# A change to a kernel

A Trainium2 kernel in raw Bass. Each change is traced through the code before it is run; then its result is given, and at the end why.

## The inputs

From the reference program:

~~~python
kernel_name = 'mk_gnn_resnorm_d2_gnn_r8_50bbb3'
~~~

The reference program's inputs, by name, type and shape:

~~~text
x: float32 [1250, 512]
src: int32 [20000]
dst: int32 [20000]
edge_attr_512: float32 [20000, 512]
L0_gnn_gate_W: float32 [512, 4]
L0_gnn_gate_b: float32 [4]
L0_gnn_Wl: float32 [4, 2, 512, 512]
L0_gnn_bl: float32 [4, 2, 512]
L0_gnn_Wr: float32 [4, 2, 512, 512]
L1_gnn_path_coeffs: float32 [64]
L1_gnn_path_indices: int32 [64, 3]
~~~

## The kernel

This version passes the check below. Parts that the changes do not touch are left out, as marked.

~~~python
import concourse.bass as bass
from concourse import mybir
from contextlib import ExitStack
from itertools import count
F32 = mybir.dt.float32
F32R = mybir.dt.float32r
BF16 = mybir.dt.bfloat16
FP16 = mybir.dt.float16
I32 = mybir.dt.int32
ALU = mybir.AluOpType
ACT = mybir.ActivationFunctionType
AX = mybir.AxisListType
P = 128
N = 1250
NT = (N + P - 1) // P
NP = NT * P
LAST = N - (NT - 1) * P
D = 512
KT = D // P
NE = 4
E = 20000
EP = 125
ET = E // EP
SEG, EXT, PATHS = 16, 32, 64
BLK = 4
# ... lines 26 to 31 stand in the diff
SPANS = [(0, 4), (4, 4), (8, 2)]
EPS = 1e-5
EXACT = 2048.0
ZV = 6
class Chain:
    def __init__(self, eng, sem):
        self.eng, self.sem, self.n = eng, sem, 0
    def __call__(self, ins):
# ... lines 40 to 58 stand in the diff
def experts_block(nc, top, dram, keep):
    ctx = ExitStack()
    with ctx:
        def sb(name, shape, dt=F32):
# ... lines 63 to 68 stand in the diff
        ATR = AT[:, :, :].bitcast(F32R)
        AGX = sb("AGX", [P, KT, NP])
        HH = sb("HH", [P, NT, D], F32R)
        HL = sb("HL", [P, NT, D], F32R)
        H1T = sb("H1T", [P, KT, 4 * P])
        AG1 = sb("AG1", [P, KT, 4 * P])
        W = sb("W", [P, 2, KT, D])
        WL, WR = W[:, 0, :, :], W[:, 1, :, :]
        BB = sb("BB", [P, 2, D])
        INV = sb("INV", [P, NP])
        T1 = sb("T1", [P, 2, D])
        T2 = sb("T2", [P, 2, D])
        GW = sb("GW", [P, KT, NE])
        GB = sb("GB", [P, NE])
        GL = sb("GL", [P, NT, NE])
        RANK = sb("RANK", [P, NT, NE])
        GM = sb("GM", [P, NT])
        GX = sb("GX", [P, NT])
        STATS = sb("STATS", [P, NT, 6])
        MV = sb("MV", [P, NT, 2])
        RSTD = sb("RSTD", [P, NT])
        wbytes = W[:, :, :, :].rearrange("p a k d -> p (a k d)")
        ohs = wbytes.bitcast(BF16)[:, NP:NP + BLK * NP].rearrange("p (b n) -> p b n", b=BLK)
        ohd = H1T[:, :, :].rearrange("p t d -> p (t d)").bitcast(BF16)[:, 0:BLK * P].rearrange("p (b n) -> p b n", b=BLK)
        iota16 = wbytes.bitcast(FP16)[:, 0:NP]
        iota32 = AGX[:, 0, :].bitcast(I32)
        ge = AGX[:, 1:3, :].rearrange("p t d -> p (t d)").bitcast(BF16)[0:EP, 0:(NT + 1) * ET].rearrange("p (w k) -> p w k", w=NT + 1)
        ind = AGX[:, 3, :].bitcast(BF16)[0:EP, 0:NT * ET].rearrange("p (w k) -> p w k", w=NT)
        deg = T1[:, :, :]
        ones16 = sb("ones16", [P, P], BF16)
        zero16 = sb("zero16", [P, P], BF16)
        ident = sb("ident", [P, P])
        identr = sb("identr", [P, P], F32R)
# ... lines 102 to 114 stand in the diff
        ranges_ready = sem("ranges_ready")
# ... lines 116 to 122 stand in the diff
        relu_done, y_added = sem("relu_done"), sem("y_added")
        var_ready, std_ready, mid_ready, mid_stored = sem("var_ready"), sem("std_ready"), sem("mid_ready"), sem("mid_stored")
        chain_v, chain_p = sem("chain_v"), sem("chain_p")
        block = ctx.enter_context(nc.Block())
# ... lines 127 to 133 stand in the diff
            sp.dma_start(X[0:LAST, NT - 1, :], dram["x"][(NT - 1) * P:N, :]).then_inc(x_loaded, 16)
# ... lines 135 to 152 stand in the diff
            nc.gpsimd.memset(X[:, NT - 1, :], 0.0).then_inc(x_zeroed, 1)
            nc.gpsimd.iota(iota32, [[1, NP]], base=0, channel_multiplier=0).then_inc(iota_i, 1)
            nc.gpsimd.memset(ones16[:, :], 1.0)
            nc.gpsimd.memset(zero16[:, :], 0.0)
# ... lines 157 to 162 stand in the diff
                    pool.wait_ge(relu_done, e * (2 * NT) + NT + t + 3)
                    nc.gpsimd.tensor_tensor(X[:, t, :], X[:, t, :], T2[:, t % 2, :], ALU.add).then_inc(y_added, 1)
        @block.scalar
        def _(act):
            n = 0
# ... lines 168 to 188 stand in the diff
                    act.wait_ge(y_added, e * NT + t + 1)
                    nc.scalar.activation(T2[:, t % 2, :], T1[:, t % 2, :], ACT.Relu, scale=keep["gates"][:, bass.ds(e * NT + t, 1)]).then_inc(relu_done, 1)
                for t in range(NT):
                    act.wait_ge(dense_read, e * (2 * NT) + t + 3)
                    nc.scalar.activation(HH[:, t, :], T1[:, t % 2, :], ACT.Relu).then_inc(relu_done, 1)
                for t0, nt in SPANS:
                    for t in range(t0, t0 + nt):
                        act.wait_ge(tr_ps, e * NT + len(SPANS) * KT + t + 1)
# ... lines 197 to 211 stand in the diff
            nc.vector.tensor_tensor(ind, ge[:, 0:NT, :], ge[:, 1:NT + 1, :], ALU.subtract).then_inc(ind_ready, 1)
            dve.wait_ge(iota_i, 1)
            dve.wait_ge(consts, 1)
            nc.vector.tensor_copy(identr[:, :], ident[:, :])
            step(nc.vector.tensor_copy(iota16, iota32))
            dve.wait_ge(counts_ps, 1)
            step(nc.vector.tensor_scalar(cnt.rearrange("p w k -> p (w k)").rearrange("p (b n) -> p b n", b=4), ps[0:1, 4:8, 0:400], 1.0, None, ALU.min))
            step(nc.vector.tensor_copy(keep["present"][:, :, :], cnt))
            asc, bp, gp, s3, m1 = sc[:, 0:64], sc[:, 64:64 + NT * NB], sc[:, 500:500 + NT * NG], sc[:, 720:720 + NT * NB], sc[:, 1130:1150]
# ... lines 221 to 224 left out
            def first_and_end(flags, size, n, lo, hi):
# ... lines 226 to 229 left out
                step(nc.vector.tensor_reduce(r, s, AX.X, ALU.max))
                step(nc.vector.tensor_scalar(r, r, -1.0, 100.0, ALU.mult, ALU.add))
                step(nc.vector.tensor_scalar(r, r, float(size - 1), None, ALU.min))
                step(nc.vector.tensor_copy(lo, r))
                step(nc.vector.tensor_scalar(r, r, 1.0, None, ALU.add))
                step(nc.vector.tensor_scalar(q[:, 0:size], asc[:, 0:size], 1.0, None, ALU.add))
                step(nc.vector.tensor_tensor(s, flags, q[:, 0:size].unsqueeze(1).broadcast_to([1, n, size]), ALU.mult))
                step(nc.vector.tensor_reduce(m2[:, 0:n], s, AX.X, ALU.max))
                step(nc.vector.tensor_tensor(r, r, m2[:, 0:n], ALU.max))
                step(nc.vector.tensor_copy(hi, r))
            iotas, m2 = sc[:, 1160:1210], sc[:, 1220:1240]
# ... lines 241 to 266 stand in the diff
                lo = dve.value_load(blocks[0:1, 0, bass.ds(w, 1)], min_val=0, max_val=NB - 1)
                hi = dve.value_load(blocks[0:1, 1, bass.ds(w, 1)], min_val=1, max_val=NB)
                with dve.Fori(lo, hi) as b:
# ... lines 270 to 276 stand in the diff
            step(nc.vector.tensor_reduce(maxdeg[:, :], degf, AX.X, ALU.max))
            nc.vector.tensor_scalar(large[:, :], maxdeg[:, :], EXACT, None, ALU.is_gt).then_inc(large_ready, 1)
            step(nc.vector.tensor_scalar(INV[:, :], degf, 1.0, None, ALU.max))
            step(nc.vector.reciprocal(INV[:, :], INV[:, :]))
            step(nc.vector.tensor_scalar(degf, degf, 1.0, None, ALU.min))
            step(nc.vector.tensor_tensor(INV[:, :], INV[:, :], degf, ALU.mult))
            n = 0
            for t0, nt in SPANS:
                for k in range(KT):
# ... lines 286 to 293 stand in the diff
                    if t == 0:
                        dve.wait_ge(bias_loaded, e * 32 + 16 * (l + 1))
                    dve.wait_ge(relu_done, e * (2 * NT) + l * NT + t + 1)
                    nc.vector.tensor_tensor(T1[:, t % 2, :], ps[:, t % 2, :], BB[:, l, :], ALU.add).then_inc(dense_read, 1)
                def low(t):
                    dve.wait_ge(relu_done, e * (2 * NT) + t + 3)
                    nc.vector.scalar_tensor_tensor(HL[:, t, :], T1[:, t % 2, :], 0.0, HH[:, t, :].bitcast(F32), ALU.max, ALU.subtract).then_inc(low_ready, 1)
                    dve.wait_ge(low_ready, e * NT + t + 2)
# ... lines 302 to 306 left out
                n = 0
                for t0, nt in SPANS:
                    for k in range(KT):
                        dve.wait_ge(agg_ps, (e + 1) * (len(SPANS) * KT) + n + 1)
                        nc.vector.tensor_tensor(AG1[:, k, 0:nt * P], ps[:, 4 + n % 4, 0:nt * P], INV[:, t0 * P:(t0 + nt) * P], ALU.mult).then_inc(agg_read, 1)
# ... lines 312 to 319 stand in the diff
            pe.wait_ge(ind_ready, 1)
            for b in range(4):
                mm = nc.tensor.matmul(ps[0:1, 4 + b, 0:400], ones16[0:EP, 0:1], ind.rearrange("p w k -> p (w k)")[:, b * 400:(b + 1) * 400], start=True, stop=True)
            mm.then_inc(counts_ps, 1)
            pe.wait_ge(x_loaded, 32)
            n = 0
            for t0, nt in SPANS:
                for k in range(KT):
                    if n >= 2:
                        pe.wait_ge(tr_read, n - 1)
                    for t in range(nt):
                        mm = nc.tensor.transpose(ps[:, 2 + n % 2, t * P:(t + 1) * P], X[:, t0 + t, k * P:(k + 1) * P], ident[:, :])
                    mm.then_inc(tr_ps, 1)
                    n += 1
            pe.wait_ge(tr_read, n)
            pe.wait_ge(gate_loaded, 48)
            for t in range(NT):
                for k in range(KT):
                    mm = nc.tensor.matmul(ps[:, 3, t * NE:(t + 1) * NE], XT[:, k, t * P:(t + 1) * P], GW[:, k, :], start=(k == 0), stop=(k == KT - 1))
            mm.then_inc(gate_ps, 1)
            pe.wait_ge(ranges_ready, 1)
            pe.sem_inc(oh_free, BLK)
            done = pe.alloc_register("oh_blocks_pe")
            pe.reg_mov(done, 0)
            with pe.Fori(0, NT) as w:
                lo = pe.value_load(blocks[0:1, 0, bass.ds(w, 1)], min_val=0, max_val=NB - 1)
                hi = pe.value_load(blocks[0:1, 1, bass.ds(w, 1)], min_val=1, max_val=NB)
                pe.wait_ge(window_read, w + 1)
                for b, width in enumerate((4 * P, 4 * P, 3 * P)):
                    nc.tensor.matmul(ps[:, b, 0:width], zero16[:, :], iota16[:, 0:width].bitcast(BF16), start=True, stop=False)
                with pe.Fori(lo, hi) as blk:
                    at = pe.snap(done, min_val=0, max_val=NT * NB)
                    for j in range(BLK):
                        pe.wait_ge(oh_ready, at * BLK + j + 1)
                        for s in range(NT):
                            nc.tensor.matmul(ps[:, s // 4, (s % 4) * P:(s % 4 + 1) * P], ohs[0:EP, j, s * P:(s + 1) * P], ohd[0:EP, j, :], start=False, stop=False, skip_group_check=True)
                        nc.tensor.matmul(ps[:, 2, 2 * P:3 * P], ones16[0:EP, :], ohd[0:EP, j, :], start=False, stop=False, skip_group_check=True).then_inc(oh_free, 1)
                    pe.reg_add(done, done, 1)
                for b, width in enumerate((4 * P, 4 * P, 3 * P)):
# ... lines 359 to 364 stand in the diff
                for s in range(NT):
                    for part in (HH, HL):
                        mm = nc.tensor.matmul(ps[:, bank, 0:nt * P], part[:, s, k * P:(k + 1) * P].bitcast(dt), counts[:, s, t0 * P:(t0 + nt) * P], start=(s == 0 and part is HH), stop=(s == NT - 1 and part is HL))
                mm.then_inc(agg_ps, 1)
            def aggregate(t0, nt, n, before):
                for k in range(KT):
                    before(n + k)
                    with pe.If(beyond < 1):
                        sum_rows(k, 4 + (n + k) % 4, t0, nt, ATR, F32R)
                    with pe.If(beyond > 0):
                        sum_rows(k, 4 + (n + k) % 4, t0, nt, AT, F32)
            pe.wait_ge(low_ready, 1)
            n = 0
            for t0, nt in SPANS:
                aggregate(t0, nt, n, lambda m: pe.wait_ge(agg_read, m - 3) if m >= 4 else None)
                n += KT
            pe.wait_ge(agg_read, n)
            with pe.Fori(0, NE) as e:
                def transposed(t):
                    pe.wait_ge(tr_read, e * NT + len(SPANS) * KT + t - 1)
                    for k in range(KT):
                        for part in (HH, HL):
# ... lines 387 to 400 stand in the diff
                n = 0
                for t0, nt in SPANS:
                    aggregate(t0, nt, n, lambda m: pe.wait_ge(agg_read, (e + 1) * (len(SPANS) * KT) + m - 3))
                    n += KT
                    for t in range(t0, t0 + nt):
                        transposed(t)
                    pe.wait_ge(agg_read, (e + 1) * (len(SPANS) * KT) + n)
                    pe.wait_ge(tr_read, e * NT + len(SPANS) * KT + t0 + nt)
                    for t in range(t0, t0 + nt):
                        dense(1, t, AG1, H1T, t - t0, t - t0)
def messages_block(nc, top, dram, keep):
    ctx = ExitStack()
    with ctx:
        def sb(name, shape, dt=F32):
            return ctx.enter_context(nc.sbuf_tensor(name, shape, dt))
        def sem(name):
            return ctx.enter_context(nc.semaphore(name))
# ... lines 418 to 420 left out
        PR = sb("PR", [P, 2, G, CW])
        DIF = sb("DIF", [P, 2, G, P], FP16)
        SQ = sb("SQ", [P, G, P])
        S = sb("S", [P, 2, G, P])
        IDX = sb("IDX", [P, 2, G], I32)
        iota_i = sb("iota_i", [P, P], I32)
        iota_f = sb("iota_f", [P, P])
        wbase = sb("wbase", [P, NT])
        zero16 = sb("zero16b", [P, P], BF16)
        zrow16 = sb("zrow16b", [P, CW], BF16)
# ... lines 431 to 442 stand in the diff
        sq_done = sem("sq_done")
        onehot_ready, sums_ps, sums_read = sem("onehot_ready"), sem("sums_ps"), sem("sums_read")
        res_loaded, var_ready, std_ready, out_ready, out_stored = sem("res_loaded"), sem("var_readyb"), sem("std_readyb"), sem("out_ready"), sem("out_stored")
        chain_v = sem("chain_vb")
        block = ctx.enter_context(nc.Block())
        def windows_of(eng, regs, g):
            eng.load(regs, keep["windows"][0:1, bass.ds(g, 1), :].rearrange("p a k -> p (a k)"))
        def bounds(eng, regs):
            return eng.snap(regs[0], min_val=0, max_val=NT - 1), eng.snap(regs[1], min_val=1, max_val=NT)
        def groups(eng, body):
            with eng.Fori(0, NG // 2) as turn:
                for half in range(2):
                    body(turn * 2 + half, half, turn)
        @block.sync
        def _(sp):
            def load(g, half, turn):
                sp.wait_ge(products_ready, (g + 1) * NC)
                sp.dma_start(X2[0:EP, half, :, :], dram["edge_attr"][bass.ds(g * (G * EP), G * EP), :].rearrange("(g p) d -> p g d", p=EP)).then_inc(x2_loaded[half], 16)
# ... lines 461 to 493 stand in the diff
            for w in range(NT):
                nc.vector.memset(wbase[:, w:w + 1], float(w * P))
            nc.vector.memset(zero16[:, :], 0.0)
            step(nc.vector.memset(zrow16[:, :], 0.0))
            nc.vector.memset(SUM[:, 0:ZV, :], 0.0).then_inc(sum_zeroed, 1)
            for credit in (dif_used, sums_ps, sums_read):
                dve.sem_inc(credit, 2)
            dve.sem_inc(products_ready, 2 * NC)
            dve.sem_inc(zeroed, 1)
# ... lines 503 to 511 left out
            def add_sums(c):
                lo, hi = bounds(dve, span)
                with dve.Fori(lo, hi) as w:
                    at = dve.snap(pairs, min_val=0, max_val=NT * NG * NC)
                    dve.wait_ge(sums_ps, at + 3)
                    acc = SUM[:, bass.ds(w, 1), c * CW:(c + 1) * CW]
                    nc.vector.tensor_tensor(acc, acc, ps[:, bass.ds((w % 2) * NC + c, 1), :], ALU.add).then_inc(sums_read, 1)
# ... lines 519 to 526 stand in the diff
                if half == 0:
                    paths[0] = load_paths(0)
                for c in range(NC):
                    off = paths[0]
                    if c == 0:
                        dve.wait_ge(x1_loaded[half], turn * (16 * G) + 16 * G)
                        dve.wait_ge(x2_loaded[half], turn * 16 + 16)
                    for j in range(PC):
                        ins = nc.vector.tensor_tensor(PR[0:EP, c % 2, :, j * EXT:(j + 1) * EXT], X1[0:EP, half, :, bass.ds(off[j], EXT)], X2[0:EP, half, :, bass.ds(off[PC + j], EXT)], ALU.mult)
                    ins.then_inc(products_ready, 1)
# ... lines 537 to 544 left out
                    else:
# ... lines 546 to 548 left out
                        with dve.If(turn < 1):
                            dve.wait_ge(sum_zeroed, 2)
                            dve.sem_inc(waited_v, 1)
                        next_windows()
            groups(dve, products)
            add_sums(NC - 1)
            dve.wait_ge(res_loaded, 16)
            for c in range(PATHS // (2 * PC)):
                regs = [dve.alloc_register(f"seg_off{c}_{i}") for i in range(2 * PC)]
                dve.load(regs, keep["path"][0:1, 2 * PATHS + c * 2 * PC:2 * PATHS + (c + 1) * 2 * PC])
                off = [dve.snap(r, True, min_val=0, max_val=D - EXT) for r in regs]
                for j in range(2 * PC):
# ... lines 561 to 567 stand in the diff
            span = [act.alloc_register(f"span_a{i}") for i in range(2)]
            act.reg_mov(made, 0)
            act.sem_inc(onehot_ready, 1)
            act.wait_ge(zeroed, 1)
            def onehots(g, half, turn):
# ... lines 573 to 591 stand in the diff
            pairs = pe.alloc_register("pairs_t")
            span = [pe.alloc_register(f"span_t{i}") for i in range(2)]
            flags = [pe.alloc_register(f"here{j}") for j in range(G)]
            pe.reg_mov(pairs, 0)
            def sums(g, half, turn):
                windows_of(pe, span, g)
                lo, hi = bounds(pe, span)
                for c in range(NC):
                    with pe.Fori(lo, hi) as w:
                        pe.wait_ge(products_ready, (g + 2) * NC + c + 1)
                        at = pe.snap(pairs, min_val=0, max_val=NT * NG * NC)
                        pe.wait_ge(onehot_ready, at + 2)
                        pe.wait_ge(sums_read, at + 1)
                        bank = ps[:, bass.ds((w % 2) * NC + c, 1), :].rearrange("p a n -> p (a n)")
                        pe.load(flags, keep["present"][0:1, bass.ds(w, 1), bass.ds(g * G, G)].rearrange("p a k -> p (a k)"))
                        here = [pe.snap(r, min_val=0, max_val=1) for r in flags]
                        nc.tensor.matmul(bank, zero16[0:EP, :], zrow16[0:EP, :], start=True, stop=True)
                        for slot in range(2):
# ... lines 610 to 616 stand in the diff
def gnn_kernel(nc, x, srcT, dstT, edge_attr, gate_W, gate_b, Wl, bl, Wr, coeffs, paths, out):
    ctx = ExitStack()
    with ctx:
        x_mid = nc.dram_tensor("x_mid", (NP, D), F32, kind="Internal").ap()
# ... lines 621 to 627 stand in the diff
            keep[name] = ctx.enter_context(nc.sbuf_tensor(name + "_kept", shape, dt))
        experts_block(nc, ctx, dram, keep)
        messages_block(nc, ctx, dram, keep)
def kernel(x, src, dst, edge_attr_512, L0_gnn_gate_W, L0_gnn_gate_b, L0_gnn_Wl, L0_gnn_bl, L0_gnn_Wr,
           L1_gnn_path_coeffs, L1_gnn_path_indices):
    import numpy as np
# ... lines 634 to 639 stand in the diff
        "dstT": c(np.asarray(dst).reshape(ET, EP).T),
        "edge_attr": c(edge_attr_512),
# ... lines 642 to 648 stand in the diff
    out = nc.dram_tensor("out_dram", (N, D), F32, kind="ExternalOutput").ap()
    gnn_kernel(nc, *args, out)
    r = run_bass_kernel_spmd(nc, [{f"in_{k}": a for k, a in arrays.items()}], core_ids=[0])
    return r.results[0]["out_dram"]
~~~

## The check

Each version is built for the chip and then run in the instruction-level simulator with its race detector on. The run must end, and the outputs must be finite and agree with the reference within bounds. A version can fail by a data race, a semaphore race, a deadlock, NaN or inf, wrong values, a read of memory that it has not written, or a refusal by the build. The simulator fills memory that was never written with NaN and refuses most reads of bytes that still belong to an earlier tile.

## Change 1, to the kernel above

~~~diff
--- before.py
+++ after.py
@@ -26,6 +26,7 @@
 NB = ET // BLK
 G = 8
 NG = ET // G
+SPLIT = 2
 PC = 16
 NC = PATHS // PC
 CW = PC * EXT
@@ -40,19 +41,19 @@
         self.n += 1
         ins.then_inc(self.sem, 1)
         self.eng.wait_ge(self.sem, self.n)
-def bcast(ap, shape):
-    return ap.broadcast_to(shape)
-def normalize(nc, step, rows, stats, mv, rstd, act_sem, dve_sem, act_at, dve_at, dve, out):
-    for t in range(NT):
+def normalize(nc, dve, step, rows, out, t0, nt, scratch, var_ready, std_ready, turn):
+    stats, mv, rstd = scratch
+    here = rstd[:, t0:t0 + nt]
+    for t in range(t0, t0 + nt):
         nc.vector.bn_stats(stats[:, t, :], rows[:, t, :])
-    step(nc.vector.memset(rstd[:, 0:1], 0.0))
-    for t in range(NT):
+    step(nc.vector.memset(here, 0.0))
+    for t in range(t0, t0 + nt):
         nc.vector.bn_aggr(mv[:, t, :], stats[:, t, :])
-    step(nc.vector.memset(rstd[:, 0:1], 0.0))
-    nc.vector.tensor_scalar(rstd[:, :], mv[:, :, 1], EPS, None, ALU.add).then_inc(dve_sem, 1)
-    dve.wait_ge(act_sem, act_at)
-    step(nc.vector.reciprocal(rstd[:, :], rstd[:, :]))
-    for t in range(NT):
+    step(nc.vector.memset(here, 0.0))
+    nc.vector.tensor_scalar(here, mv[:, t0:t0 + nt, 1], EPS, None, ALU.add).then_inc(var_ready, 1)
+    dve.wait_ge(std_ready, turn + 1)
+    step(nc.vector.reciprocal(here, here))
+    for t in range(t0, t0 + nt):
         ins = nc.vector.tensor_scalar(out[:, t, :], rows[:, t, :], mv[:, t, 0:1], rstd[:, t:t + 1],
                                       ALU.subtract, ALU.mult)
     return ins
@@ -63,6 +64,8 @@
             return ctx.enter_context(nc.sbuf_tensor(name, shape, dt))
         def sem(name):
             return ctx.enter_context(nc.semaphore(name))
+        dst = sb("dst", [EP, ET], I32)
+        srcF = sb("srcF", [EP, ET])
         X = sb("X", [P, NT, D])
         XT = sb("XT", [P, KT, NP])
         AT = sb("AT", [P, NT, NP])
@@ -102,13 +105,14 @@
         maxdeg = sb("maxdeg", [P, 1])
         large = sb("large", [P, 1], I32)
         MID = XT[:, :, :].rearrange("p k n -> p (k n)").rearrange("p (t d) -> p t d", d=D)
-        cnt = XT[0:1, 0:2, :].rearrange("p t d -> p (t d)")[:, 0:NT * ET].rearrange("p (w k) -> p w k", w=NT)
-        sc = XT[0:1, 2:3, :].rearrange("p t d -> p (t d)")
+        cnt = H1T[0:1, :, :].rearrange("p t d -> p (t d)")[:, BLK * P // 2:BLK * P // 2 + NT * ET].rearrange("p (w k) -> p w k", w=NT)
+        sc = AG1[0:1, :, :].rearrange("p t d -> p (t d)")
         degf = AG1[:, :, :].rearrange("p t d -> p (t d)")[:, 0:NP]
         blocks = sb("blocks", [1, 2, NT], I32)
         ps = ctx.enter_context(nc.psum_tensor("ps", [P, 8, D], F32))
         x_loaded, idx_loaded, gate_loaded = sem("x_loaded"), sem("idx_loaded"), sem("gate_loaded")
-        weights_loaded, bias_loaded = sem("weights_loaded"), sem("bias_loaded")
+        left_loaded, right_loaded, bias_loaded = sem("left_loaded"), sem("right_loaded"), sem("bias_loaded")
+        left_used, right_used = sem("left_used"), sem("right_used")
         x_zeroed, consts, iota_i = sem("x_zeroed"), sem("consts"), sem("iota_i")
         iota_h, ind_ready, counts_ps = sem("iota_h"), sem("ind_ready"), sem("counts_ps")
         counts_read = sem("counts_read")
@@ -116,7 +120,7 @@
         oh_ready, oh_free = sem("oh_ready"), sem("oh_free")
         window_ps, window_read = sem("window_ps"), sem("window_read")
         tr_ps, tr_read = sem("tr_ps"), sem("tr_read")
-        gate_ps, gate_sub, gate_exp, gates_ready = sem("gate_ps"), sem("gate_sub"), sem("gate_exp"), sem("gates_ready")
+        gate_ps, gate_sub, gate_exp = sem("gate_ps"), sem("gate_sub"), sem("gate_exp")
         high_ready, low_ready, large_ready = sem("high_ready"), sem("low_ready"), sem("large_ready")
         agg_ps, agg_read = sem("agg_ps"), sem("agg_read")
         dense_ps, dense_read = sem("dense_ps"), sem("dense_read")
@@ -127,7 +131,7 @@
         @block.sync
         def _(sp):
             sp.dma_start(keep["src"][:, :], dram["srcT"]).then_inc(idx_loaded, 16)
-            sp.dma_start(keep["dst"][:, :], dram["dstT"]).then_inc(idx_loaded, 16)
+            sp.dma_start(dst[:, :], dram["dstT"]).then_inc(idx_loaded, 16)
             sp.dma_start(keep["path"][:, :], dram["paths"].rearrange("(a n) -> a n", a=1)).then_inc(idx_loaded, 16)
             sp.dma_start(X[:, 0:NT - 1, :], dram["x"][0:(NT - 1) * P, :].rearrange("(t p) d -> p t d", p=P)).then_inc(x_loaded, 16)
             sp.wait_ge(x_zeroed, 1)
@@ -135,18 +139,17 @@
             sp.dma_start(GW[:, :, :], dram["gate_W"].rearrange("(k p) e -> p k e", p=P)).then_inc(gate_loaded, 16)
             sp.dma_start(GB[:, :], dram["gate_b"].partition_broadcast(P)).then_inc(gate_loaded, 16)
             sp.dma_start(keep["coef"][:, :], dram["coeffs"].partition_broadcast(P)).then_inc(gate_loaded, 16)
-            sp.wait_ge(window_ps, NT)
             with sp.Fori(0, NE) as e:
                 for l in range(2):
-                    sp.wait_ge(dense_read, e * (2 * NT) + l * NT + 2)
-                    wl = dram["Wl"][bass.ds(e, 1), l, :, :].rearrange("e (k p) o -> p (e k) o", p=P)
-                    wr = dram["Wr"][bass.ds(e, 1), l, :, :].rearrange("e (k p) o -> p (e k) o", p=P)
-                    sp.dma_start(WL[:, :, :], wl).then_inc(weights_loaded, 16)
-                    sp.dma_start(WR[:, :, :], wr).then_inc(weights_loaded, 16)
+                    sp.wait_ge(left_used, e * 2 + l + 1)
+                    sp.dma_start(WL[:, :, :], dram["Wl"][bass.ds(e, 1), l, :, :].rearrange("e (k p) o -> p (e k) o", p=P)).then_inc(left_loaded, 16)
+                    sp.wait_ge(right_used, e * 2 + l + 1)
+                    sp.dma_start(WR[:, :, :], dram["Wr"][bass.ds(e, 1), l, :, :].rearrange("e (k p) o -> p (e k) o", p=P)).then_inc(right_loaded, 16)
                     sp.dma_start(BB[:, l, :], dram["bl"][bass.ds(e, 1), l, :].rearrange("e d -> (e d)").partition_broadcast(P)).then_inc(bias_loaded, 16)
-            sp.wait_ge(mid_ready, 1)
-            sp.dma_start(dram["x_mid"].rearrange("(t p) d -> p t d", p=P), MID).then_inc(mid_stored, 16)
-            sp.wait_ge(mid_stored, 16)
+            for i, (t0, nt) in enumerate(SPANS):
+                sp.wait_ge(mid_ready, i + 1)
+                sp.dma_start(dram["x_mid"][t0 * P:(t0 + nt) * P, :].rearrange("(t p) d -> p t d", p=P), MID[:, t0:t0 + nt, :]).then_inc(mid_stored, 16)
+            sp.wait_ge(mid_stored, 16 * len(SPANS))
         @block.gpsimd
         def _(pool):
             step = Chain(pool, chain_p)
@@ -157,6 +160,9 @@
             step(nc.gpsimd.memset(ident[:, :], 0.0))
             nc.gpsimd.affine_select(out=ident[:, :], in_=ident[:, :], compare_op=ALU.not_equal, fill=1.0,
                                     base=0, pattern=[[-1, P]], channel_multiplier=1).then_inc(consts, 1)
+            pool.wait_ge(x_loaded, 32)
+            pool.wait_ge(high_ready, 1)
+            nc.gpsimd.tensor_tensor(HL[:, :, :], X[:, :, :], HH[:, :, :].bitcast(F32), ALU.subtract).then_inc(low_ready, 1)
             pool.sem_inc(y_added, 2)
             with pool.Fori(0, NE) as e:
                 for t in range(NT):
@@ -168,21 +174,23 @@
             for t0, nt in SPANS:
                 for k in range(KT):
                     act.wait_ge(tr_ps, n + 1)
-                    if (t0, k) == (0, 0):
-                        act.wait_ge(ranges_ready, 1)
                     nc.scalar.copy(XT[:, k, t0 * P:(t0 + nt) * P], ps[:, 2 + n % 2, 0:nt * P]).then_inc(tr_read, 1)
                     n += 1
             for t in range(NT):
                 last = nc.scalar.copy(HH[:, t, :], X[:, t, :])
             last.then_inc(high_ready, 1)
-            act.wait_ge(gate_sub, 1)
-            nc.scalar.activation(GL[:, :, :], GL[:, :, :], ACT.Exp).then_inc(gate_exp, 1)
             act.sem_inc(window_read, 1)
             with act.Fori(0, NT) as w:
                 act.wait_ge(window_ps, w + 1)
                 for b, (t0, nt) in enumerate(SPANS):
                     nc.scalar.copy(AT[:, t0:t0 + nt, bass.ds(w * P, P)], ps[:, b, 0:nt * P].rearrange("p (t n) -> p t n", n=P))
                 nc.scalar.copy(degf[:, bass.ds(w * P, P)], ps[:, 2, 2 * P:3 * P]).then_inc(window_read, 1)
+            act.wait_ge(gate_sub, 1)
+            nc.scalar.activation(GL[:, :, :], GL[:, :, :], ACT.Exp).then_inc(gate_exp, 1)
+            def root(i):
+                t0, nt = SPANS[i]
+                act.wait_ge(var_ready, i + 1)
+                nc.scalar.activation(RSTD[:, t0:t0 + nt], RSTD[:, t0:t0 + nt], ACT.Sqrt).then_inc(std_ready, 1)
             with act.Fori(0, NE) as e:
                 def gated(t):
                     act.wait_ge(dense_read, e * (2 * NT) + NT + t + 3)
@@ -197,15 +205,17 @@
                         nc.scalar.copy(H1T[:, :, (t - t0) * P:(t - t0 + 1) * P], ps[:, 2 + t % 2, :].rearrange("p (k n) -> p k n", n=P)).then_inc(tr_read, 1)
                     for t in range(t0, t0 + nt):
                         gated(t)
-            act.wait_ge(var_ready, 1)
-            nc.scalar.activation(RSTD[:, :], RSTD[:, :], ACT.Sqrt).then_inc(std_ready, 1)
+                    if t0 > 0:
+                        with act.If(e > NE - 2):
+                            root(SPANS.index((t0, nt)) - 1)
+            root(len(SPANS) - 1)
         @block.vector
         def _(dve):
             step = Chain(dve, chain_v)
             dve.wait_ge(idx_loaded, 48)
-            nc.vector.tensor_copy(keep["srcF"][:, :], keep["src"][:, :])
+            nc.vector.tensor_copy(srcF[:, :], keep["src"][:, :])
             nc.vector.tensor_scalar(keep["path"][:, :], keep["path"][:, :], EXT, None, ALU.mult)
-            step(nc.vector.tensor_scalar(keep["dstF"][:, :], keep["dst"][:, :], -1.0, float(NP), ALU.max, ALU.min))
+            step(nc.vector.tensor_scalar(keep["dstF"][:, :], dst[:, :], -1.0, float(NP), ALU.max, ALU.min))
             for w in range(NT + 1):
                 last = nc.vector.tensor_scalar(ge[:, w, :], keep["dstF"][:, :], float(w * P), None, ALU.is_ge)
             step(last)
@@ -241,26 +251,25 @@
             first_and_end(bp3, NB, NT, blocks[:, 0, :], blocks[:, 1, :])
             first_and_end(gp3.rearrange("p w g -> p g w"), NT, NG, keep["windows"][:, :, 0], keep["windows"][:, :, 1])
             nc.vector.memset(m2, 0.0).then_inc(ranges_ready, 1)
-            dve.wait_ge(high_ready, 1)
-            nc.vector.tensor_tensor(HL[:, :, :], X[:, :, :], HH[:, :, :].bitcast(F32), ALU.subtract).then_inc(low_ready, 1)
-            dve.wait_ge(gate_loaded, 48)
-            dve.wait_ge(gate_ps, 1)
-            step(nc.vector.tensor_tensor(GL[:, :, :], ps[:, 3, 0:NT * NE].rearrange("p (t e) -> p t e", e=NE), GB[:, :].unsqueeze(1).broadcast_to([P, NT, NE]), ALU.add))
-            step(nc.vector.tensor_reduce(GM[:, :], GL[:, :, :], AX.X, ALU.max))
-            nc.vector.tensor_tensor(GL[:, :, :], GL[:, :, :], GM[:, :].unsqueeze(2).broadcast_to([P, NT, NE]), ALU.subtract).then_inc(gate_sub, 1)
-            dve.wait_ge(gate_exp, 1)
-            step(nc.vector.tensor_reduce(GM[:, :], GL[:, :, :], AX.X, ALU.add))
-            step(nc.vector.reciprocal(GM[:, :], GM[:, :]))
-            step(nc.vector.tensor_tensor(GL[:, :, :], GL[:, :, :], GM[:, :].unsqueeze(2).broadcast_to([P, NT, NE]), ALU.mult))
-            step(nc.vector.memset(RANK[:, :, :], 0.0))
-            for a in range(NE):
-                for b in range(a + 1, NE):
-                    step(nc.vector.tensor_tensor(GX[:, :], GL[:, :, b], GL[:, :, a], ALU.is_gt))
-                    nc.vector.tensor_tensor(RANK[:, :, a], RANK[:, :, a], GX[:, :], ALU.add)
-                    step(nc.vector.tensor_tensor(RANK[:, :, b], RANK[:, :, b], GX[:, :], ALU.subtract))
-                    step(nc.vector.tensor_scalar(RANK[:, :, b], RANK[:, :, b], 1.0, None, ALU.add))
-            step(nc.vector.tensor_scalar(RANK[:, :, :], RANK[:, :, :], 1.5, None, ALU.is_lt))
-            nc.vector.tensor_tensor(keep["gates"][:, :].rearrange("p (e t) -> p t e", e=NE), GL[:, :, :], RANK[:, :, :], ALU.mult).then_inc(gates_ready, 1)
+            def gates():
+                dve.wait_ge(gate_loaded, 48)
+                dve.wait_ge(gate_ps, 1)
+                step(nc.vector.tensor_tensor(GL[:, :, :], ps[:, 3, 0:NT * NE].rearrange("p (t e) -> p t e", e=NE), GB[:, :].unsqueeze(1).broadcast_to([P, NT, NE]), ALU.add))
+                step(nc.vector.tensor_reduce(GM[:, :], GL[:, :, :], AX.X, ALU.max))
+                nc.vector.tensor_tensor(GL[:, :, :], GL[:, :, :], GM[:, :].unsqueeze(2).broadcast_to([P, NT, NE]), ALU.subtract).then_inc(gate_sub, 1)
+                dve.wait_ge(gate_exp, 1)
+                step(nc.vector.tensor_reduce(GM[:, :], GL[:, :, :], AX.X, ALU.add))
+                step(nc.vector.reciprocal(GM[:, :], GM[:, :]))
+                step(nc.vector.tensor_tensor(GL[:, :, :], GL[:, :, :], GM[:, :].unsqueeze(2).broadcast_to([P, NT, NE]), ALU.mult))
+                step(nc.vector.memset(RANK[:, :, :], 0.0))
+                for a in range(NE):
+                    for b in range(a + 1, NE):
+                        step(nc.vector.tensor_tensor(GX[:, :], GL[:, :, b], GL[:, :, a], ALU.is_gt))
+                        nc.vector.tensor_tensor(RANK[:, :, a], RANK[:, :, a], GX[:, :], ALU.add)
+                        step(nc.vector.tensor_tensor(RANK[:, :, b], RANK[:, :, b], GX[:, :], ALU.subtract))
+                        step(nc.vector.tensor_scalar(RANK[:, :, b], RANK[:, :, b], 1.0, None, ALU.add))
+                step(nc.vector.tensor_scalar(RANK[:, :, :], RANK[:, :, :], 1.5, None, ALU.is_lt))
+                nc.vector.tensor_tensor(keep["gates"][:, :].rearrange("p (e t) -> p t e", e=NE), GL[:, :, :], RANK[:, :, :], ALU.mult)
             done = dve.alloc_register("oh_blocks")
             dve.reg_mov(done, 0)
             with dve.Fori(0, NT) as w:
@@ -270,7 +279,7 @@
                     at = dve.snap(done, min_val=0, max_val=NT * NB)
                     for j in range(BLK):
                         dve.wait_ge(oh_free, at * BLK + j + 1)
-                        nc.vector.tensor_scalar(ohs[0:EP, j, :], iota16[0:EP, :], keep["srcF"][:, bass.ds(b * BLK + j, 1)], None, ALU.is_equal)
+                        nc.vector.tensor_scalar(ohs[0:EP, j, :], iota16[0:EP, :], srcF[:, bass.ds(b * BLK + j, 1)], None, ALU.is_equal)
                         nc.vector.tensor_scalar(ohd[0:EP, j, :], iota16[0:EP, bass.ds(w * P, P)], keep["dstF"][:, bass.ds(b * BLK + j, 1)], None, ALU.is_equal).then_inc(oh_ready, 1)
                     dve.reg_add(done, done, 1)
             dve.wait_ge(window_read, NT + 1)
@@ -286,8 +295,14 @@
                     dve.wait_ge(agg_ps, n + 1)
                     nc.vector.tensor_tensor(AGX[:, k, t0 * P:(t0 + nt) * P], ps[:, 4 + n % 4, 0:nt * P], INV[:, t0 * P:(t0 + nt) * P], ALU.mult).then_inc(agg_read, 1)
                     n += 1
+                if t0 == 0:
+                    gates()
             dve.sem_inc(dense_read, 2)
             dve.sem_inc(relu_done, 2)
+            def normalized(i):
+                t0, nt = SPANS[i]
+                dve.wait_ge(y_added, (NE - 1) * NT + t0 + nt + 2)
+                normalize(nc, dve, step, X, MID, t0, nt, (STATS, MV, RSTD), var_ready, std_ready, i).then_inc(mid_ready, 1)
             with dve.Fori(0, NE) as e:
                 def biased(l, t):
                     dve.wait_ge(dense_ps, e * (2 * NT) + l * NT + t + 1)
@@ -312,8 +327,10 @@
                         n += 1
                     for t in range(t0, t0 + nt):
                         biased(1, t)
-            dve.wait_ge(y_added, NE * NT + 2)
-            normalize(nc, step, X, STATS, MV, RSTD, std_ready, var_ready, 1, 1, dve, MID).then_inc(mid_ready, 1)
+                    if t0 > 0:
+                        with dve.If(e > NE - 2):
+                            normalized(SPANS.index((t0, nt)) - 1)
+            normalized(len(SPANS) - 1)
         @block.tensor
         def _(pe):
             pe.wait_ge(consts, 1)
@@ -359,6 +376,8 @@
                     mm = nc.tensor.matmul(ps[:, b, 0:width], zero16[:, :], iota16[:, 0:width].bitcast(BF16), start=False, stop=True)
                 mm.then_inc(window_ps, 1)
             pe.wait_ge(window_read, NT + 1)
+            pe.sem_inc(left_used, 1)
+            pe.sem_inc(right_used, 1)
             pe.wait_ge(large_ready, 1)
             beyond = pe.value_load(large[0:1, 0:1], min_val=0, max_val=1)
             def sum_rows(k, bank, t0, nt, counts, dt):
@@ -387,14 +406,20 @@
                             mm = nc.tensor.matmul(ps[:, 2 + t % 2, k * P:(k + 1) * P], part[:, t, k * P:(k + 1) * P], identr[:, :], start=(part is HH), stop=(part is HL))
                     mm.then_inc(tr_ps, 1)
                 def dense(l, t, agg, own, a, o):
+                    pe.wait_ge(dense_read, e * (2 * NT) + l * NT + t + 1)
                     if t == 0:
-                        pe.wait_ge(weights_loaded, e * 64 + 32 * (l + 1))
-                    pe.wait_ge(dense_read, e * (2 * NT) + l * NT + t + 1)
+                        pe.wait_ge(left_loaded, e * 32 + 16 * (l + 1))
                     for k in range(KT):
-                        nc.tensor.matmul(ps[:, t % 2, :], agg[:, k, a * P:(a + 1) * P], WL[:, k, :], start=(k == 0), stop=False)
+                        mm = nc.tensor.matmul(ps[:, t % 2, :], agg[:, k, a * P:(a + 1) * P], WL[:, k, :], start=(k == 0), stop=False)
+                    if t == NT - 1:
+                        mm.then_inc(left_used, 1)
+                    if t == 0:
+                        pe.wait_ge(right_loaded, e * 32 + 16 * (l + 1))
                     for k in range(KT):
                         mm = nc.tensor.matmul(ps[:, t % 2, :], own[:, k, o * P:(o + 1) * P], WR[:, k, :], start=False, stop=(k == KT - 1))
                     mm.then_inc(dense_ps, 1)
+                    if t == NT - 1:
+                        pe.drain().then_inc(right_used, 1)
                 for t in range(NT):
                     dense(0, t, AGX, XT, t, t)
                 pe.wait_ge(low_ready, (e + 1) * NT + 1)
@@ -431,12 +456,15 @@
         STATS = sb("STATSb", [P, NT, 6])
         MV = sb("MVb", [P, NT, 2])
         RSTD = sb("RSTDb", [P, NT])
+        HI = sb("HI", [P, SPLIT, CW], F32R)
+        LO = sb("LO", [P, SPLIT, CW], F32R)
         ROW = X1[:, :, :, :].rearrange("p a g d -> p (a g) d")[:, 0:NT, :]
         OUT = PR[:, :, :, :].rearrange("p a g d -> p (a g) d")[:, 0:NT, :]
         ps = ctx.enter_context(nc.psum_tensor("psb", [P, 8, D], F32))
         x2_loaded = [sem(f"x2_loaded{i}") for i in range(2)]
         x1_loaded = [sem(f"x1_loaded{i}") for i in range(2)]
         idx_ready, waited, waited_v, sum_zeroed = sem("idx_ready"), sem("waited"), sem("waited_v"), sem("sum_zeroed")
+        high_ready, low_ready = sem("high_readyb"), sem("low_readyb")
         consts, iota_sem, zeroed = sem("constsb"), sem("iota_semb"), sem("zeroed")
         dif_ready, dif_used = sem("dif_ready"), sem("dif_used")
         products_ready = sem("products_ready")
@@ -461,33 +489,47 @@
             groups(sp, load)
             sp.wait_ge(products_ready, (NG + 2) * NC)
             sp.dma_start(ROW, dram["x_mid"].rearrange("(t p) d -> p t d", p=P)).then_inc(res_loaded, 16)
-            sp.wait_ge(out_ready, 1)
-            sp.dma_start(dram["out"][0:(NT - 1) * P, :].rearrange("(t p) d -> p t d", p=P), OUT[:, 0:NT - 1, :]).then_inc(out_stored, 16)
+            for i, (t0, nt) in enumerate(SPANS):
+                sp.wait_ge(out_ready, i + 1)
+                whole = min(nt, NT - 1 - t0)
+                sp.dma_start(dram["out"][t0 * P:(t0 + whole) * P, :].rearrange("(t p) d -> p t d", p=P), OUT[:, t0:t0 + whole, :]).then_inc(out_stored, 16)
             sp.dma_start(dram["out"][(NT - 1) * P:N, :], OUT[0:LAST, NT - 1, :]).then_inc(out_stored, 16)
-            sp.wait_ge(out_stored, 32)
+            sp.wait_ge(out_stored, 16 * (len(SPANS) + 1))
         @block.gpsimd
         def _(pool):
             nc.gpsimd.iota(iota_i[:, :], [[1, P]], base=0, channel_multiplier=0).then_inc(iota_sem, 1)
             pool.wait_ge(iota_sem, 1)
             nc.gpsimd.tensor_copy(iota_f[:, :], iota_i[:, :]).then_inc(consts, 1)
             pool.wait_ge(consts, 1)
-            def gather(g, half, turn):
+            def prepare(g, half):
                 pool.wait_ge(products_ready, (g + 1) * NC)
+                pool.wait_ge(dif_used, g + 1)
                 dst = keep["dstF"][:, bass.ds(g * G, G)]
-                pool.wait_ge(dif_used, g + 1)
                 nc.gpsimd.tensor_tensor(DIF[0:EP, half, :, :], iota_f[0:EP, :].unsqueeze(1).broadcast_to([EP, G, P]), dst.unsqueeze(2).broadcast_to([EP, G, P]), ALU.subtract).then_inc(dif_ready, 1)
                 nc.gpsimd.tensor_copy(IDX[0:EP, half, :], keep["src"][:, bass.ds(g * G, G)]).then_inc(idx_ready, 1)
                 pool.wait_ge(idx_ready, g + 1)
                 pool.sem_inc(waited, 1)
-                for j in range(G):
+            def gather(half, tiles):
+                for j in tiles:
                     nc.gpsimd.indirect_dma_start(out=X1[0:EP, half, j, :], out_offset=None, in_=dram["x_mid"],
                                                  in_offset=bass.IndirectOffsetOnAxis(ap=IDX[0:EP, half, j:j + 1], axis=0)).then_inc(x1_loaded[half], 16)
-            for half in range(2):
-                gather(half, half, 0)
+            def group(g, half, following):
+                if following:
+                    prepare(g + 1, 1 - half)
+                    gather(1 - half, range(0, 2))
+                for c in range(NC):
+                    pool.wait_ge(high_ready, g * NC + c + 1)
+                    nc.gpsimd.tensor_tensor(LO[0:EP, :, :], PR[0:EP, c % 2, G - SPLIT:G, :], HI[0:EP, :, :].bitcast(F32), ALU.subtract).then_inc(low_ready, 1)
+                    if following and c < 2:
+                        gather(1 - half, range(2 + 3 * c, 5 + 3 * c))
+            prepare(0, 0)
+            gather(0, range(G))
             nc.gpsimd.memset(SUM[:, ZV:NT, :], 0.0).then_inc(sum_zeroed, 1)
-            with pool.Fori(1, NG // 2) as turn:
+            with pool.Fori(0, NG // 2 - 1) as turn:
                 for half in range(2):
-                    gather(turn * 2 + half, half, turn)
+                    group(turn * 2 + half, half, True)
+            group(NG - 2, 0, True)
+            group(NG - 1, 1, False)
         @block.vector
         def _(dve):
             step = Chain(dve, chain_v)
@@ -519,8 +561,7 @@
                     dve.reg_add(pairs, pairs, 1)
             def load_paths(c):
                 regs = [dve.alloc_register(f"path_off{next(made)}") for _ in range(2 * PC)]
-                dve.load(regs[0:PC], keep["path"][0:1, c * PC:(c + 1) * PC])
-                dve.load(regs[PC:], keep["path"][0:1, PATHS + c * PC:PATHS + (c + 1) * PC])
+                dve.load(regs, keep["path"][0:1, c * 2 * PC:(c + 1) * 2 * PC])
                 return [dve.snap(r, True, min_val=0, max_val=D - EXT) for r in regs]
             paths, made = [None], count()
             def products(g, half, turn):
@@ -561,7 +602,8 @@
                     p = c * 2 * PC + j
                     seg = ROW[:, :, bass.ds(off[j], EXT)]
                     step(nc.vector.scalar_tensor_tensor(seg, SUM[:, :, p * EXT:(p + 1) * EXT], keep["coef"][:, p:p + 1], seg, ALU.mult, ALU.add))
-            normalize(nc, step, ROW, STATS, MV, RSTD, std_ready, var_ready, 1, 1, dve, OUT).then_inc(out_ready, 1)
+            for i, (t0, nt) in enumerate(SPANS):
+                normalize(nc, dve, step, ROW, OUT, t0, nt, (STATS, MV, RSTD), var_ready, std_ready, i).then_inc(out_ready, 1)
         @block.scalar
         def _(act):
             made = act.alloc_register("pairs_a")
@@ -573,19 +615,26 @@
                 act.wait_ge(dif_ready, g + 1)
                 windows_of(act, span, g)
                 lo, hi = bounds(act, span)
+                def onehot(w):
+                    at = act.snap(made, min_val=0, max_val=NT * NG * NC)
+                    act.wait_ge(onehot_ready, at + 1)
+                    nc.scalar.activation(SQ[0:EP, :, :], DIF[0:EP, half, :, :], ACT.Square, bias=wbase[0:EP, bass.ds(w, 1)]).then_inc(sq_done, 1)
+                    act.wait_ge(sq_done, at + 1)
+                    act.wait_ge(sums_ps, at + 1)
+                    nc.scalar.activation(S[0:EP, bass.ds(at % 2, 1), :, :].rearrange("p a g n -> p (a g) n"), SQ[0:EP, :, :], ACT.Relu, bias=1.0, scale=-1.0).then_inc(onehot_ready, 1)
+                    act.reg_add(made, made, 1)
                 for c in range(NC):
-                    with act.Fori(lo, hi) as w:
-                        at = act.snap(made, min_val=0, max_val=NT * NG * NC)
-                        act.wait_ge(onehot_ready, at + 1)
-                        nc.scalar.activation(SQ[0:EP, :, :], DIF[0:EP, half, :, :], ACT.Square, bias=wbase[0:EP, bass.ds(w, 1)]).then_inc(sq_done, 1)
-                        act.wait_ge(sq_done, at + 1)
-                        act.wait_ge(sums_ps, at + 1)
-                        nc.scalar.activation(S[0:EP, bass.ds(at % 2, 1), :, :].rearrange("p a g n -> p (a g) n"), SQ[0:EP, :, :], ACT.Relu, bias=1.0, scale=-1.0).then_inc(onehot_ready, 1)
-                        act.reg_add(made, made, 1)
+                    onehot(lo)
+                    act.wait_ge(products_ready, (g + 2) * NC + c + 1)
+                    act.wait_ge(sums_ps, act.snap(made, min_val=1, max_val=NT * NG * NC) + 1)
+                    nc.scalar.copy(HI[0:EP, :, :], PR[0:EP, c % 2, G - SPLIT:G, :]).then_inc(high_ready, 1)
+                    with act.Fori(lo + 1, hi) as w:
+                        onehot(w)
                 act.drain().then_inc(dif_used, 1)
             groups(act, onehots)
-            act.wait_ge(var_ready, 1)
-            nc.scalar.activation(RSTD[:, :], RSTD[:, :], ACT.Sqrt).then_inc(std_ready, 1)
+            for i, (t0, nt) in enumerate(SPANS):
+                act.wait_ge(var_ready, i + 1)
+                nc.scalar.activation(RSTD[:, t0:t0 + nt], RSTD[:, t0:t0 + nt], ACT.Sqrt).then_inc(std_ready, 1)
         @block.tensor
         def _(pe):
             pe.wait_ge(zeroed, 1)
@@ -610,7 +659,13 @@
                             with pe.If(at % 2 < 1 if slot == 0 else at % 2 > 0):
                                 for j in range(G):
                                     with pe.If(here[j] > 0):
-                                        nc.tensor.matmul(bank, S[0:EP, slot, j, :], PR[0:EP, c % 2, j, :], start=False, stop=True, skip_group_check=True)
+                                        onehot, rows = S[0:EP, slot, j, :], PR[0:EP, c % 2, j, :]
+                                        if j < G - SPLIT:
+                                            nc.tensor.matmul(bank, onehot, rows, start=False, stop=True, skip_group_check=True)
+                                        else:
+                                            pe.wait_ge(low_ready, g * NC + c + 1)
+                                            for part in (HI[0:EP, j - (G - SPLIT), :], LO[0:EP, j - (G - SPLIT), :]):
+                                                nc.tensor.matmul(bank, onehot.bitcast(F32R), part, start=False, stop=True, skip_group_check=True)
                         nc.tensor.matmul(bank[:, 0:1], zero16[0:EP, :], zrow16[0:EP, 0:1], start=False, stop=True, skip_group_check=True).then_inc(sums_ps, 1)
                         pe.reg_add(pairs, pairs, 1)
             groups(pe, sums)
@@ -621,7 +676,7 @@
         dram = dict(x=x, srcT=srcT, dstT=dstT, edge_attr=edge_attr, gate_W=gate_W, gate_b=gate_b,
                     Wl=Wl, bl=bl, Wr=Wr, coeffs=coeffs, paths=paths, out=out, x_mid=x_mid)
         keep = {}
-        for name, shape, dt in (("src", [EP, ET], I32), ("dst", [EP, ET], I32), ("srcF", [EP, ET], F32),
+        for name, shape, dt in (("src", [EP, ET], I32),
                                 ("dstF", [EP, ET], F32), ("path", [1, 3 * PATHS], I32), ("coef", [P, PATHS], F32),
                                 ("gates", [P, NE * NT], F32), ("present", [1, NT, ET], mybir.dt.uint8),
                                 ("windows", [1, NG, 2], I32)):
@@ -634,6 +689,7 @@
     import concourse.bacc as bacc
     from concourse.bass_utils import run_bass_kernel_spmd
     c = np.ascontiguousarray
+    paths = np.asarray(L1_gnn_path_indices)
     arrays = {
         "x": c(x),
         "srcT": c(np.asarray(src).reshape(ET, EP).T),
@@ -642,7 +698,7 @@
         "gate_W": c(L0_gnn_gate_W), "gate_b": c(L0_gnn_gate_b),
         "Wl": c(L0_gnn_Wl), "bl": c(L0_gnn_bl), "Wr": c(L0_gnn_Wr),
         "coeffs": c(L1_gnn_path_coeffs),
-        "paths": c(np.asarray(L1_gnn_path_indices).T).reshape(3 * PATHS),
+        "paths": np.concatenate([c(paths[:, 0:2].reshape(NC, PC, 2).transpose(0, 2, 1)).reshape(-1), paths[:, 2]]),
     }
     nc = bacc.Bacc("TRN2", target_bir_lowering=False, num_devices=1)
     args = [nc.dram_tensor(f"in_{k}", a.shape, mybir.dt.from_np(a.dtype), kind="ExternalInput").ap() for k, a in arrays.items()]
~~~

### Trace

**Step 1. Hunks in order.**
- `SPLIT = 2`; `normalize` works on one span and slices `rstd`, with waits counted by `turn`.
- `dst` and `srcF` leave `keep` for the experts block. `cnt` moves to H1T, `sc` to AG1.
- `weights_loaded` splits in two; `left_used` and `right_used` are new; `gates_ready` goes.
- The x_mid store is made per span.
- Pool computes the first HL.
- ACT drops its `ranges_ready` wait, its Exp moves after the windows, and `root(i)` appears. DVE wraps the gates in `gates()` and adds `normalized(i)`.
- `dense` waits and signals per weight half.
- Messages: HI, LO, `high_readyb` and `low_readyb`; stores per span; Pool split into `prepare`, `gather` and `group`; one path load; ACT `onehot` plus the HI copy; F32R matmul pairs for j = 6, 7; host path order.

**Step 2. Aliases in H1T and AG1.** `ohd` takes 4*128 bf16, which is words 0..255 of H1T. `cnt` takes words 256..1855 of 2048, so they are disjoint. `sc` uses up to word 1240 of AG1's 2048. ACT writes `degf` (AG1 words 0..1279) only after `window_ps`. PE reaches the windows after `pe.wait_ge(ranges_ready, 1)`, and that is incremented by DVE's last listed scratch write. XT no longer holds scratch, so the removed ACT wait protected nothing that remains.

**Step 3. First HL on Pool.** Pool waits `x_loaded` 32, the full total of two DMAs, and `high_ready` 1. All operands are SBUF, so Pool may use them. Can `low_ready` 1 be met by a DVE increment? DVE's first `low` follows aggregation results, and PE starts those after `low_ready >= 1`, so Pool's increment comes first. ACT's later HH writes sit behind the same chain.

**Step 4. Gates moved.** Scores stay in PSUM bank 3. Windows write banks 0..2 and aggregation writes 4..7. The next PE write to bank 3 is a `transposed` stage after `pe.wait_ge(agg_read, n)` with n = 12. DVE gives increments 5..12 after `gates()`. ACT's Exp waits `gate_sub`, and ACT has by then finished the windows that DVE waited for. ACT's first read of `keep["gates"]` follows a later DVE `dense_read` increment.

**Step 5. Weight halves.** PE increments both `used` semaphores to 1 after `window_read` NT+1. By then the last window's matmuls are copied out, and the DVE one-hot writes that read `iota16` were consumed through `oh_ready`. The W aliases are therefore free.
SP waits `e*2+l+1`: 1 and 2 for e=0, 3 and 4 for e=1, 7 and 8 for e=3. PE adds one per layer at t=9, so after e=0, l=0 it is 2.
The left increment is on the last WL matmul. The right one is on `pe.drain()`; the Trainium skill's PSUM page says a drain waits until the engine is idle. `left_loaded` targets are 16, 32, 48 and so on, with one load in flight, because the next needs `left_used`, which PE gives after the prior load.
BB[:,1] for e=1 is written after layer 0 of e=1 finished on PE. Its `dense(0,9)` waited `dense_read` 30, less the credit 2 is 28 biases, so all 20 of e=0 are done. BB[:,0] for e=1 needs layer 1 of e=0 ended, with `dense_read` 20, or 18 biases, past its ten readers.

**Step 6. Normalising inside the last expert.** `e > NE - 2` holds only for e=3, so each absolute Chain value inside the If is met once. i=0 waits `y_added` 30+4+2=36, i=1 waits 40 and the final one 42; with credit 2 these are tiles 3, 7 and 9.
Is there a cycle? After biased tiles 4..7 DVE waits for tiles 0..3. ACT `gated(3)` needs `dense_read` 76, already given, and Pool follows. ACT does `gated(7)` and then `root(0)`, whose `var_ready` DVE supplies. The same order holds for span 2.
MID overlays XT. Its last reader is `dense(0, ...)` of e=3, and all ten layer-0 results were already biased. RSTD, MV and STATS slices are separate, and each memset step waits for the preceding bn instructions. SP stores each span after its `mid_ready`, and waits 48 only at the end.

**Step 7. SBUF.** Lines 418-420, where the large message buffers stand, are left out. Taking the shapes their uses imply: X1, X2 and PR at 32768 each, SUM 81920, DIF 4096, SQ 4096, S 8192, IDX 64, iotas 1024, wbase 40, zeros 1280, statistics 360, HI and LO 8192. That is 207568. The kept tensors are 640+640+768+256+160+1600+160 = 4224. The total is 211792 against about 212,800, leaving about 1,000 bytes, enough for small padding. Experts only move 1280 bytes from kept to local.

**Step 8. Pool groups.** NG=20. `prepare(0,0)` and its gather run first; turns 0..8 cover groups 0..17, then 18 prepares 19, and 19 prepares none. Gather tiles are 0,1, then 2..4, then 5..7: all eight once.
`prepare(1)` waits `products_ready` 8 and `dif_used` 2, both initial credits. `prepare(g+1)` waits for products and one-hots of g-1, the last users of X1 and DIF in that half; the gathers that read IDX were waited for, through `x1_loaded`, before those products.
Could this block LO of g-1? Pool finished those before entering g. DVE's late `add_sums(3)` of g-1 follows products of g chunk 0, whose eight gathers were all issued by the end of g-1's chunk 1. No cycle forms.

**Step 9. HI and LO.** After `onehot(lo)`, with made = m+1, ACT waits `sums_ps` m+2; minus credit 2 that is all m earlier pairs. For the first chunk m=0 it passes at once. So PE's reads of old HI and LO are over.
Is Pool's old HI read ordered too? PE's `low_ready` wait sits inside `If(here[j] > 0)`. Every edge tile lies in some window of the group's span, so j=6 or 7 triggers it in at least one pair per chunk, and `sums_ps` carries it on.
ACT waits `(g+2)*NC+c+1` with credit 8, which is exactly chunk c's products. PR is overwritten two chunks later, after DVE's `add_sums(c)`, hence after PE, Pool and ACT read it. Products c do not depend on ACT's remaining one-hots of c, so ACT does not deadlock.
With hi = lo+1 the `Fori(lo + 1, hi)` is empty; the printed lines do not show that case's lowering, a small risk.

**Step 10. F32R pairs.** S holds 0 and 1, exact under the bitcast. The moving operand is HI or LO [125,512], one bank wide. HI and LO are written as F32R by ACT and Pool, and their sum keeps the product nearly to fp32. The zero matmul precedes them and the rest use `start=False`, so they accumulate.

**Step 11. Paths and output.** The host puts 16 first offsets and then 16 second offsets per chunk, and one load of 32 registers reads exactly that; `seg_off` already loads 32. The third column stays at 2*PATHS. Output stores cover 4, 4 and 1 whole tiles plus the tail, four increments of 16 = 64, which matches the wait.

**Step 12. Weighing.** No fault was found. The riskiest new access is ACT overwriting HI while PE or Pool may still read it; it is closed by the wait on `sums_ps` at `made + 1` together with PE's `low_ready` wait. Residual doubt lies in the margin of about 1,000 bytes and the empty loop. The forecast is a pass.

Verdict before the run: it passes the check (chance of passing: 83 in 100).

### Result

The version deadlocked.

~~~text
DeadlockException: Deadlock detected!
simulate(): machine quiescent with 11 timeline(s) still parked — deadlock:
  Core 0: PL waits for ACT, ACT waits for PE, PE waits for PL.
  The program has branches, so an instruction said to be still to come may never run.
  Core 0: PL is stuck at I-2981 (TensorTensor, kernel.py:522): high_readyb (Sem148) is 1 and must be >= 2. ACT I-5433 (TensorCopy, kernel.py:630) adds 1 on each pass of its loop, and ACT is stuck in that loop at I-5491; 7 more instructions would add to it.
  Core 0: ACT is stuck at I-5491 (TensorCopy, kernel.py:630): sums_ps (Sem158) is 3 and must be >= 4. PE I-6080 (Matmult, kernel.py:669) adds 1 on each pass of its loop, and PE is stuck in that loop at I-6240; 7 more instructions would add to it.
  Core 0: PE is stuck at I-6240 (Matmult, kernel.py:668): low_readyb (Sem149) is 1 and must be >= 2. PL I-2968 (TensorTensor, kernel.py:522) adds 1 on each pass of its loop, and PL is stuck in that loop at I-2981; 15 more instructions would add to it.
  Core 0: SP is stuck at I-7396 (FusedRegOps, just before kernel.py:488): products_ready (Sem155) is 11 and m
~~~

## Trying a fix

Step 9 names the place, the empty `Fori(lo + 1, hi)`, as a small risk. PE has `sums_ps` 3, two credits and one pair, and already waits for `low_readyb` 2 in chunk 1, so group 0 spans one window. ACT wants `made + 1` = 4, so `made` is 3 after two `onehot(lo)` calls: the empty loop ran once. The repair must leave no empty loop.

~~~diff
--- before.py
+++ after.py
@@ -625,9 +625,8 @@
                     act.reg_add(made, made, 1)
                 for c in range(NC):
-                    onehot(lo)
                     act.wait_ge(products_ready, (g + 2) * NC + c + 1)
-                    act.wait_ge(sums_ps, act.snap(made, min_val=1, max_val=NT * NG * NC) + 1)
+                    act.wait_ge(sums_ps, act.snap(made, min_val=0, max_val=NT * NG * NC) + 2)
                     nc.scalar.copy(HI[0:EP, :, :], PR[0:EP, c % 2, G - SPLIT:G, :]).then_inc(high_ready, 1)
-                    with act.Fori(lo + 1, hi) as w:
+                    with act.Fori(lo, hi) as w:
                         onehot(w)
                 act.drain().then_inc(dif_used, 1)
~~~

The loop again covers `lo` to `hi`, as PE's does, and never starts empty. With `made` = m, the wait for m+2 less two credits still covers all m earlier pairs, so HI is free. The first one-hot now follows the copy; only PE's pair m needs it, and that pair needs chunk c's products anyway, so no cycle forms. What remains is a hidden fault in the F32R pairs or the reordered gathers, which never ran far. Chance of passing: 84 in 100.

The patched version passed the check.

The pass bears out the count: with the range from `lo` to `hi`, the loop never starts empty, and the run ends with right values. The patch cures the fault and keeps the HI and LO split. It gives up an overlap: the first one-hot of each chunk was issued before the waits on `products_ready` and `sums_ps`, and now follows them and the HI copy. The patched version was not run on a chip.

## Why change 1 failed

The rule that decides the case is that a loop with register bounds runs its body once even when its range is empty. It comes from the arithmetic of the message, and the passing run agrees with it.

The old `act.Fori(lo, hi)` was safe because `first_and_end` makes `hi` at least `lo + 1`. Peeling off one pass used up exactly that guarantee.

A chip run of the failing version would very likely hang as well (not run): the cycle lies in the built semaphore waits, and the Trainium skill's page on debugging hangs names unsatisfiable waits as a cause.

The trace in hindsight. Step 9 met the exact place and passed over it: "With hi = lo+1 the `Fori(lo + 1, hi)` is empty; the printed lines do not show that case's lowering, a small risk." It never worked the one-window case with an extra pass.

The printed `first_and_end` copies `lo`, adds 1.0 and takes the maximum with that value before writing `hi`. That both admits one-window spans and keeps the earlier loops over these ranges at one pass or more, a hint that the lowering needs it.

The same step's "ACT does not deadlock" and its claim that `sums_ps` at made + 1 covers "all m earlier pairs" both rest on `made` matching PE's pair count. Step 8's "No cycle forms" weighs only the prepares, gathers and DVE's late sums, and there it stands; the cycle over Pool, ACT and PE runs through the waits of Step 9. Step 12 named the right wait and rightly took it as closing the overwrite of HI, but weighed it only as a guard, not as a wait whose target PE might never reach. The patched version keeps that wait with the same margin, as `made` plus 2 taken before the loop.

To carry over. When the first pass of a register-bounded loop is peeled off, check whether the remaining range can be empty and run that case with one unwanted pass. If a counter in the body feeds semaphore targets, that pass shifts every later wait that uses the counter; a branch that guards the loop, or a loop that keeps its full, non-empty range, avoids this.
